# A change to a kernel

A Trainium2 kernel in raw Bass. Each change is traced through the code before it is run; then its result is given, and at the end why.

## The inputs

From the reference program:

~~~python
kernel_name = 'mk_dlrm_tower_d1_rec_r8_6a1820'
~~~

The reference program's inputs, by name, type and shape:

~~~text
dense_ctx: float32 [512, 16]
ids: int32 [512, 32]
tbl_0: float32 [125000, 32]
tbl_1: float32 [12500, 32]
tbl_2: float32 [125000, 32]
tbl_3: float32 [12500, 32]
tbl_4: float32 [125000, 32]
tbl_5: float32 [1000, 32]
tbl_6: float32 [1000, 32]
tbl_7: float32 [12500, 32]
tbl_8: float32 [1250, 32]
tbl_9: float32 [125000, 32]
tbl_10: float32 [1250, 32]
tbl_11: float32 [1250, 32]
tbl_12: float32 [1250, 32]
tbl_13: float32 [1000, 32]
tbl_14: float32 [125000, 32]
tbl_15: float32 [1250, 32]
tbl_16: float32 [125000, 32]
tbl_17: float32 [125000, 32]
tbl_18: float32 [1250, 32]
tbl_19: float32 [12500, 32]
tbl_20: float32 [1000, 32]
tbl_21: float32 [1250, 32]
tbl_22: float32 [1250, 32]
tbl_23: float32 [12500, 32]
tbl_24: float32 [12500, 32]
tbl_25: float32 [1250, 32]
tbl_26: float32 [1000, 32]
tbl_27: float32 [1000, 32]
tbl_28: float32 [12500, 32]
tbl_29: float32 [1000, 32]
tbl_30: float32 [1250, 32]
tbl_31: float32 [1000, 32]
W_top1: float32 [272, 512]
b_top1: float32 [512]
W_top2: float32 [512, 256]
b_top2: float32 [256]
W_top3: float32 [256, 1]
L0_rec_filter_0: float32 [1, 1024, 128]
L0_rec_filter_1: float32 [1, 4096, 128]
~~~

## The kernel

This version passes the check below.

~~~python
from contextlib import ExitStack
import concourse.bass as bass
from concourse import mybir
FIELDS, DIM, BATCH = 32, 32, 512
MAPS = 128
QUARTERS = 128 // FIELDS
ROWS = BATCH // QUARTERS
TILES = 4
CHUNKS = ROWS // TILES
COLS = TILES * 128
RUN = TILES * DIM
SHIFTS = 4
GROUPS = 4
SPLIT = 2
WHOLE = GROUPS - SPLIT
BANK = 512
V_SUMS = [(slice(0, FIELDS), slice(1, GROUPS)), (slice(FIELDS, 2 * FIELDS), slice(0, GROUPS)),
          (slice(2 * FIELDS, 4 * FIELDS), slice(0, GROUPS))]
HEADS = BANK // MAPS
BANKS = FIELDS // HEADS
HALF = BANKS // 2
FEEDS = HALF * HEADS
DRING, ARING = 4, 2
SEL_WIDE = 2 * 128 - QUARTERS
CTX, TOP1, TOP2 = 16, 512, 256
T1, T2 = TOP1 // 128, TOP2 // 128
W_PIECES = BANKS
W_EARLY = 5
W_PIECE = FIELDS * MAPS // W_PIECES
FOLDS = [(slice(2, 9), slice(9, 16)), (slice(2, 5), slice(5, 8)), (slice(2, 4), slice(4, 9, 4))]
WARM_UPS = 14
LEAD = 3
def dlrm_tower(nc, table, ids, dense, w0a, w0b, w0c, w1, wt1, bt1, wt2, bt2, wt3, select, identity, out):
    fp32, f32r, i32 = mybir.dt.float32, mybir.dt.float32r, mybir.dt.int32
    ALU = mybir.AluOpType
    ACT = mybir.ActivationFunctionType
    AX = mybir.AxisListType
    with ExitStack() as ctx:
        def sb(name, shape, dt=fp32):
            return ctx.enter_context(nc.sbuf_tensor(name, shape, dt))
        def sem(name):
            return ctx.enter_context(nc.semaphore(name))
        x_rows = nc.dram_tensor("x_rows", (2, 2 * FIELDS, COLS), fp32, kind="Internal").ap()
        raw_ids = sb("raw_ids", [128, ROWS + 1], i32)
        all_ids = sb("all_ids", [128, ROWS], i32)
        row_ids = [sb(f"row_ids{p}", [128, TILES], i32) for p in range(2)]
        emb = [sb(f"emb{p}", [128, RUN]) for p in range(2)]
        weigh = [sb(f"weigh{p}", [128, TILES, FIELDS]) for p in range(2)]
        x_same = [sb(f"x_same{p}", [128, COLS]) for p in range(2)]
        x_shift = [sb(f"x_shift{p}", [128, GROUPS, COLS]) for p in range(2)]
        x_last = [sb(f"x_last{p}", [3 * FIELDS, COLS]) for p in range(2)]
        z = [sb(f"z{p}", [128, GROUPS, COLS]) for p in range(2)]
        z_last = [sb(f"z_last{p}", [3 * FIELDS, COLS]) for p in range(2)]
        z_hi = sb("z_hi", [128, SPLIT, COLS], f32r)
        z_lo = sb("z_lo", [128, SPLIT, COLS], f32r)
        z_parts = [sb(f"z_parts{p}", [3 * FIELDS, COLS], f32r) for p in range(2)]
        v = sb("v", [128, GROUPS, MAPS])
        v_b = sb("v_b", [128, GROUPS, MAPS])
        v_last = sb("v_last", [3 * FIELDS, MAPS])
        v_hi = sb("v_hi", [128, SPLIT, MAPS], f32r)
        v_lo = sb("v_lo", [128, SPLIT, MAPS], f32r)
        v_parts = sb("v_parts", [3 * FIELDS, MAPS], f32r)
        cur1 = [sb(f"cur1_{p}", [128, COLS]) for p in range(2)]
        cur_hi = [sb(f"cur_hi{p}", [128, COLS], f32r) for p in range(2)]
        cur_lo = [sb(f"cur_lo{p}", [128, COLS], f32r) for p in range(2)]
        w_raw = sb("w_raw", [128, FIELDS * MAPS])
        w_hi = sb("w_hi", [128, FIELDS * MAPS], f32r)
        w_lo = sb("w_lo", [128, FIELDS * MAPS], f32r)
        part = [sb(f"part{p}", [128, TILES, 2, MAPS]) for p in range(2)]
        prod = [sb(f"prod{i}", [128, FEEDS, MAPS]) for i in range(TILES)]
        side = [sb(f"side{p}", [128, TILES, MAPS]) for p in range(2)]
        both = sb("both", [128, TILES, MAPS])
        whole = sb("whole", [128, TILES, MAPS])
        cur2_hi = [sb(f"cur2_hi{p}", [128, TILES, MAPS], f32r) for p in range(2)]
        cur2_lo = [sb(f"cur2_lo{p}", [128, TILES, MAPS], f32r) for p in range(2)]
        sel_wide = sb("sel_wide", [128, SEL_WIDE])
        sel = [sb(f"sel{p}", [128, 128], f32r) for p in range(2)]
        ident = sb("ident", [128, 128])
        pool1 = sb("pool1", [128, TILES, CHUNKS * QUARTERS])
        pool2_rows = sb("pool2_rows", [128, TILES, MAPS])
        pool2 = sb("pool2", [128, BATCH])
        ctx_sb = sb("ctx_sb", [CTX, BATCH])
        wt1_sb = sb("wt1_sb", [128, 2, TOP1])
        wt1_ctx = sb("wt1_ctx", [CTX, TOP1])
        bt1_sb = sb("bt1_sb", [128, T1])
        wt2_sb = sb("wt2_sb", [128, T1, TOP2])
        bt2_sb = sb("bt2_sb", [128, T2])
        wt3_sb = sb("wt3_sb", [128, T2])
        h1 = w_raw[:, 0:T1 * BATCH].rearrange("n (f b) -> n f b", f=T1)
        h2 = w_raw[:, T1 * BATCH:(T1 + T2) * BATCH].rearrange("n (f b) -> n f b", f=T2)
        y_sb = sb("y_sb", [1, BATCH])
        def ps(name):
            return ctx.enter_context(nc.psum_tensor(name, [128, BANK], fp32))
        t_dve = [ps(f"t_dve{r}") for r in range(DRING)]
        t_act = [ps(f"t_act{r}") for r in range(ARING)]
        acc1 = ps("acc1")
        acc_pool2 = ps("acc_pool2")
        ids_loaded, v_loaded, sel_loaded, top_loaded = (
            sem("ids_loaded"), sem("v_loaded"), sem("sel_loaded"), sem("top_loaded"))
        w_loaded = [sem(f"w_loaded{k}") for k in range(W_PIECES)]
        gathered = [sem(f"gathered{p}") for p in range(2)]
        rows_written = [sem(f"rows_written{p}") for p in range(2)]
        x_first = [sem(f"x_first{p}") for p in range(2)]
        x_rest = [sem(f"x_rest{p}") for p in range(2)]
        out_written = sem("out_written")
        ids_ready = sem("ids_ready")
        row_ids_ready = sem("row_ids_ready")
        v_ready, wh_ready, wl_ready = sem("v_ready"), sem("wh_ready"), sem("wl_ready")
        weigh_ready = sem("weigh_ready")
        z_ready = sem("z_ready")
        z_rounded = sem("z_rounded")
        pair_rounded = sem("pair_rounded")
        z_parts_ready = sem("z_parts_ready")
        z_lo_ready = sem("z_lo_ready")
        layer1_done = sem("layer1_done")
        hi_ready, cur1_ready = sem("hi_ready"), sem("cur1_ready")
        lo_ready = sem("lo_ready")
        pool1_ready = sem("pool1_ready")
        dve_bank, act_bank = sem("dve_bank"), sem("act_bank")
        added = sem("added")
        weighed = sem("weighed")
        folded = sem("folded")
        side_ready = sem("side_ready")
        summed = sem("summed")
        sel_ready = sem("sel_ready")
        cur2_hi_ready = sem("cur2_hi_ready")
        cur2_ready = sem("cur2_ready")
        pool2_done = sem("pool2_done")
        pool2_rows_ready, pool2_turned, pool2_ready = sem("pool2_rows_ready"), sem("pool2_turned"), sem("pool2_ready")
        top1_done, top2_done, top3_done = sem("top1_done"), sem("top2_done"), sem("top3_done")
        h1_ready, h2_ready, y_ready = sem("h1_ready"), sem("h2_ready"), sem("y_ready")
        block = ctx.enter_context(nc.Block())
        def wait(eng, s, value):
            if not (isinstance(value, int) and value <= 0):
                eng.wait_ge(s, value)
        def over_chunks(eng, chunk, head=2, tail=2, after_head=None):
            for c in range(head):
                chunk(c, c % 2)
            if after_head is not None:
                after_head()
            with eng.Fori(head // 2, (CHUNKS - tail) // 2) as pair:
                for parity in range(2):
                    chunk(pair * 2 + parity, parity)
            for c in range(CHUNKS - tail, CHUNKS):
                chunk(c, c % 2)
        def before(c, parity):
            return (c - parity) // 2
        @block.sync
        def _(sp):
            sp.dma_start(raw_ids[:, :], ids).then_inc(ids_loaded, 16)
            def chunk(c, p):
                turn = before(c, p) + 1
                wait(sp, layer1_done, c - 1)
                sp.wait_ge(gathered[p], turn * (16 * TILES))
                rows = x_rows[p].rearrange("h (q c) -> q h c", q=QUARTERS)
                sp.dma_start(rows[:, 0:FIELDS], emb[p][:, :]).then_inc(rows_written[p], 16)
                sp.dma_start(rows[:, FIELDS:2 * FIELDS], emb[p][:, :]).then_inc(rows_written[p], 16)
                sp.wait_ge(rows_written[p], turn * (16 * 2))
                src = x_rows[p]
                first, stride = src.offset, COLS
                sp.dma_start(x_same[p][:, :],
                             bass.AP(src.tensor, first, [[0, SHIFTS], [stride, FIELDS], [1, COLS]])).then_inc(x_first[p], 16)
                def shifted(first_group, groups):
                    return bass.AP(src.tensor, first + first_group * stride,
                                   [[GROUPS * stride, SHIFTS], [stride, FIELDS], [1, groups * COLS]])
                sp.dma_start(x_shift[p][:, 0:WHOLE, :].rearrange("p g c -> p (g c)"),
                             shifted(0, WHOLE)).then_inc(x_first[p], 16)
                sp.dma_start(x_last[p][:, :],
                             bass.AP(src.tensor, first + FIELDS // 2 * stride,
                                     [[0, 3], [stride, FIELDS], [1, COLS]])).then_inc(x_rest[p], 16)
                sp.dma_start(x_shift[p][:, WHOLE:GROUPS, :].rearrange("p g c -> p (g c)"),
                             shifted(WHOLE, SPLIT)).then_inc(x_rest[p], 16)
            def top_loads():
                sp.dma_start(ctx_sb[:, :], dense).then_inc(top_loaded, 16)
                sp.dma_start(ident[:, :], identity).then_inc(top_loaded, 16)
                sp.dma_start(wt1_sb[:, :, :], wt1[0:256, :].rearrange("(k p) n -> p k n", p=128)).then_inc(top_loaded, 16)
                sp.dma_start(wt1_ctx[:, :], wt1[256:256 + CTX, :]).then_inc(top_loaded, 16)
                sp.dma_start(bt1_sb[:, :], bt1).then_inc(top_loaded, 16)
                sp.dma_start(wt2_sb[:, :, :], wt2.rearrange("(k p) n -> p k n", p=128)).then_inc(top_loaded, 16)
                sp.dma_start(bt2_sb[:, :], bt2).then_inc(top_loaded, 16)
                sp.dma_start(wt3_sb[:, :], wt3).then_inc(top_loaded, 16)
            over_chunks(sp, chunk, after_head=top_loads)
            sp.wait_ge(y_ready, 1)
            sp.dma_start(out, y_sb[:, :]).then_inc(out_written, 16)
            sp.wait_ge(out_written, 16)
        @block.gpsimd
        def _(pool):
            def stage(c, p):
                wait(pool, rows_written[p], before(c, p) * (16 * 2))
                wait(pool, weigh_ready, c - 1)
                nc.gpsimd.tensor_copy(row_ids[p][:, :], all_ids[:, bass.ds(c * TILES, TILES)]).then_inc(row_ids_ready, 1)
            def gather(p, which):
                for i in which:
                    nc.gpsimd.indirect_dma_start(
                        emb[p][:, i * DIM:(i + 1) * DIM], None, table,
                        bass.IndirectOffsetOnAxis(ap=row_ids[p][:, i:i + 1], axis=0)).then_inc(gathered[p], 16)
            def lower_last(c, p):
                low = slice(0, FIELDS)
                pool.wait_ge(z_rounded, c + 1)
                nc.gpsimd.tensor_tensor(z_parts[p][low, :], z_last[p][low, :], z_parts[p][low, :].bitcast(fp32),
                                        ALU.subtract).then_inc(z_parts_ready, 1)
            def lower_pair(c, p):
                pool.wait_ge(pair_rounded, c)
                pool.wait_ge(layer1_done, c)
                nc.gpsimd.tensor_tensor(z_lo[:, 0, :], z[p][:, WHOLE, :], z_hi[:, 0, :].bitcast(fp32),
                                        ALU.subtract).then_inc(z_parts_ready, 1)
            def fold(c, i, p, staged=None):
                src = prod[i]
                tile = c * TILES + i
                pool.wait_ge(weighed, (tile + 1) * HALF)
                for step, (dst, other) in enumerate(FOLDS):
                    if step > 0:
                        pool.wait_ge(folded, tile * len(FOLDS) + step)
                    nc.gpsimd.tensor_tensor(src[:, dst, :], src[:, dst, :], src[:, other, :], ALU.add).then_inc(folded, 1)
                pool.wait_ge(folded, (tile + 1) * len(FOLDS))
                if i == 0:
                    wait(pool, summed, (c - 1) * 2)
                if staged is not None:
                    pool.wait_ge(row_ids_ready, staged + 1)
                nc.gpsimd.tensor_tensor(side[p][:, i, :], src[:, 2, :], src[:, 3, :], ALU.add).then_inc(side_ready, 1)
            pool.wait_ge(ids_ready, 1)
            for c in range(LEAD):
                stage(c, c % 2)
                pool.wait_ge(row_ids_ready, c + 1)
                gather(c % 2, range(TILES))
            lower_last(0, 0)
            lower_last(1, 1)
            def chunk(c, p):
                ahead = not (isinstance(c, int) and c + LEAD >= CHUNKS)
                if not (isinstance(c, int) and c + 1 >= CHUNKS):
                    lower_pair(c + 1, 1 - p)
                for i in range(TILES):
                    if ahead and i == 0:
                        stage(c + LEAD, (p + LEAD) % 2)
                    fold(c, i, p, staged=c + LEAD if ahead and i == 0 else None)
                    if ahead:
                        gather((p + LEAD) % 2, ((0,), (1,), (2, 3), ())[i])
                if not (isinstance(c, int) and c + 2 >= CHUNKS):
                    lower_last(c + 2, p)
            over_chunks(pool, chunk, tail=4)
        @block.scalar
        def _(act):
            act.dma_start(v[:, :, :], w0a).then_inc(v_loaded, 16)
            act.dma_start(v_b[:, :, :], w0b).then_inc(v_loaded, 16)
            act.dma_start(v_last[:, :], bass.AP(w0c.tensor, w0c.offset, [[0, 3], [MAPS, FIELDS], [1, MAPS]])
                          ).then_inc(v_loaded, 16)
            act.dma_start(sel_wide[:, :], select).then_inc(sel_loaded, 16)
            def load_w(k):
                w = slice(k * W_PIECE, (k + 1) * W_PIECE)
                act.dma_start(w_raw[:, w], w1[:, w]).then_inc(w_loaded[k], 16)
            def upper_w(k):
                w = slice(k * W_PIECE, (k + 1) * W_PIECE)
                act.wait_ge(w_loaded[k], 16)
                nc.scalar.activation(w_hi[:, w], w_raw[:, w], ACT.Copy).then_inc(wh_ready, 1)
            def relu1(c, p):
                act.wait_ge(layer1_done, c + 1)
                wait(act, act_bank, (c - 1) * (TILES * HALF))
                nc.scalar.activation(cur_hi[p][:, :].rearrange("m (i q d) -> m i q d", i=TILES, q=QUARTERS),
                                     acc1[:, :].rearrange("m (q i d) -> m i q d", i=TILES, q=QUARTERS),
                                     ACT.Relu).then_inc(hi_ready, 1)
                wait(act, pool1_ready, c - 1)
                nc.scalar.activation(cur1[p][:, :], acc1[:, :], ACT.Relu).then_inc(cur1_ready, 1)
            def round_last(c, p):
                act.wait_ge(z_ready, c * 3 + 2)
                wait(act, layer1_done, c - 1)
                nc.scalar.activation(z_parts[p][:, :], z_last[p][:, :], ACT.Copy).then_inc(z_rounded, 1)
            def round_pair(c, p):
                act.wait_ge(z_ready, c * 3 + 3)
                act.wait_ge(layer1_done, c)
                nc.scalar.activation(z_hi[:, :, :], z[p][:, WHOLE:GROUPS, :], ACT.Copy).then_inc(pair_rounded, 1)
            def relu2(c, p):
                act.wait_ge(summed, c * 2 + 2)
                wait(act, pool2_done, c - 1)
                nc.scalar.activation(cur2_hi[p][:, :, :], whole[:, :, :], ACT.Relu).then_inc(cur2_hi_ready, 1)
            def weigh_tile(c, i, p):
                tile = c * TILES + i
                wait(act, side_ready, tile - TILES + 1)
                wait(act, added, (tile - TILES) * FEEDS + 2)
                if i == 0:
                    act.wait_ge(weigh_ready, c + 1)
                for k in range(HALF):
                    act.wait_ge(act_bank, tile * HALF + k + 1)
                    for j in range(HEADS):
                        h = HEADS * 2 * k + j
                        last = nc.scalar.activation(prod[i][:, HEADS * k + j, :],
                                                    t_act[k % ARING][:, j * MAPS:(j + 1) * MAPS], ACT.Copy,
                                                    scale=weigh[p][:, i, h:h + 1])
                    last.then_inc(weighed, 1)
            def chunk(c, p):
                for i in range(TILES):
                    weigh_tile(c, i, p)
                    if i == 0 and isinstance(c, int) and c == 0:
                        round_last(1, 1)
                    if i == 0 and not (isinstance(c, int) and c + 1 >= CHUNKS):
                        round_pair(c + 1, 1 - p)
                    if i == 1 and not (isinstance(c, int) and c == 0):
                        relu2(c - 1, 1 - p)
                    if i == 1 and not (isinstance(c, int) and c + 1 >= CHUNKS):
                        relu1(c + 1, 1 - p)
                    if i == 2 and not (isinstance(c, int) and c + 2 >= CHUNKS):
                        round_last(c + 2, p)
            for k in range(W_EARLY):
                load_w(k)
            for k in range(W_EARLY):
                upper_w(k)
            act.wait_ge(x_rest[0], 16 * 2)
            for k in range(W_EARLY, W_PIECES):
                load_w(k)
            round_last(0, 0)
            upper_w(W_EARLY)
            relu1(0, 0)
            for k in range(W_EARLY + 1, W_PIECES):
                upper_w(k)
            over_chunks(act, chunk)
            relu2(CHUNKS - 1, (CHUNKS - 1) % 2)
            act.wait_ge(top_loaded, 16 * 8)
            for f in range(T1):
                act.wait_ge(top1_done, f + 1)
                nc.scalar.activation(h1[:, f, :], t_dve[f][:, :], ACT.Relu, bias=bt1_sb[:, f:f + 1]).then_inc(h1_ready, 1)
            for f in range(T2):
                act.wait_ge(top2_done, f + 1)
                nc.scalar.activation(h2[:, f, :], t_act[f][:, :], ACT.Relu, bias=bt2_sb[:, f:f + 1]).then_inc(h2_ready, 1)
            act.wait_ge(top3_done, 1)
            nc.scalar.activation(y_sb[:, :], acc1[0:1, :], ACT.Copy).then_inc(y_ready, 1)
        @block.vector
        def _(dve):
            dve.wait_ge(ids_loaded, 16)
            nc.vector.tensor_tensor(all_ids[:, :], raw_ids[:, 0:ROWS], raw_ids[:, ROWS:ROWS + 1].to_broadcast([128, ROWS]),
                                    ALU.add).then_inc(ids_ready, 1)
            def transpose(c, p):
                dve.wait_ge(gathered[p], (before(c, p) + 1) * (16 * TILES))
                wait(dve, weighed, (c - 1) * (TILES * HALF))
                wait(dve, added, (c - 1) * (TILES * FEEDS))
                nc.vector.transpose(weigh[p][:, :, :].rearrange("p i h -> p (i h)"), emb[p][:, :]).then_inc(weigh_ready, 1)
            def products(c, p, which):
                turn = before(c, p) + 1
                if which == 0:
                    dve.wait_ge(x_first[p], turn * (16 * 2))
                    wait(dve, layer1_done, c - 1)
                elif which == 2:
                    dve.wait_ge(x_rest[p], turn * (16 * 2))
                if which < 2:
                    g = slice(which * 2, which * 2 + 2)
                    nc.vector.tensor_tensor(z[p][:, g, :], x_shift[p][:, g, :],
                                            x_same[p][:, None, :].to_broadcast([128, 2, COLS]),
                                            ALU.mult).then_inc(z_ready, 1)
                else:
                    nc.vector.tensor_tensor(z_last[p][:, :], x_last[p][:, :], x_same[p][0:3 * FIELDS, :],
                                            ALU.mult).then_inc(z_ready, 1)
            def lower_pair(c, p):
                dve.wait_ge(pair_rounded, c)
                dve.wait_ge(layer1_done, c)
                nc.vector.tensor_tensor(z_lo[:, 1, :], z[p][:, WHOLE + 1, :], z_hi[:, 1, :].bitcast(fp32),
                                        ALU.subtract).then_inc(z_lo_ready, 1)
            def lower(c, p):
                dve.wait_ge(cur1_ready, c + 1)
                wait(dve, act_bank, (c - 1) * (TILES * HALF))
                nc.vector.tensor_tensor(
                    cur_lo[p][:, :].rearrange("m (i q d) -> m i q d", i=TILES, q=QUARTERS),
                    cur1[p][:, :].rearrange("m (q i d) -> m i q d", i=TILES, q=QUARTERS),
                    cur_hi[p][:, :].bitcast(fp32).rearrange("m (i q d) -> m i q d", i=TILES, q=QUARTERS),
                    ALU.subtract).then_inc(lo_ready, 1)
            def pooling1(c, p):
                dst = pool1[:, :, bass.ds(c * QUARTERS, QUARTERS)]
                nc.vector.tensor_reduce(dst.rearrange("m i q -> m q i"),
                                        cur1[p][:, :].rearrange("m (q i d) -> m q i d", i=TILES, q=QUARTERS),
                                        AX.X, ALU.add).then_inc(pool1_ready, 1)
            def add_tile(c, i, p):
                tile = c * TILES + i
                if i == 0:
                    wait(dve, summed, (c - 1) * 2)
                    dve.wait_ge(weigh_ready, c + 1)
                for k in range(HALF):
                    dve.wait_ge(dve_bank, tile * HALF + k + 1)
                    for j in range(HEADS):
                        h, step = HEADS * (2 * k + 1) + j, HEADS * k + j
                        src = t_dve[k % DRING][:, j * MAPS:(j + 1) * MAPS]
                        dst = part[p][:, i, step % 2, :]
                        w = weigh[p][:, i, h:h + 1]
                        if step < 2:
                            if step == 0:
                                dve.wait_ge(weighed, tile * HALF + 1)
                            nc.vector.scalar_tensor_tensor(dst, src, w, prod[i][:, step, :],
                                                           ALU.mult, ALU.add).then_inc(added, 1)
                        else:
                            dve.wait_ge(added, tile * FEEDS + step - 1)
                            nc.vector.scalar_tensor_tensor(dst, src, w, dst, ALU.mult, ALU.add).then_inc(added, 1)
            def finish(c, p):
                dve.wait_ge(added, (c + 1) * (TILES * FEEDS))
                nc.vector.tensor_tensor(both[:, :, :], part[p][:, :, 0, :], part[p][:, :, 1, :], ALU.add).then_inc(summed, 1)
                dve.wait_ge(side_ready, (c + 1) * TILES)
                dve.wait_ge(summed, c * 2 + 1)
                wait(dve, cur2_hi_ready, c)
                nc.vector.tensor_tensor(whole[:, :, :], both[:, :, :], side[p][:, :, :], ALU.add).then_inc(summed, 1)
            def lower2(c, p):
                dve.wait_ge(summed, c * 2 + 2)
                dve.wait_ge(cur2_hi_ready, c + 1)
                wait(dve, pool2_done, c - 1)
                nc.vector.scalar_tensor_tensor(cur2_lo[p][:, :, :], whole[:, :, :], 0.0,
                                               cur2_hi[p][:, :, :].bitcast(fp32), ALU.max,
                                               ALU.subtract).then_inc(cur2_ready, 1)
            def place(c, p):
                wait(dve, pool2_done, c - 1)
                nc.vector.tensor_copy(sel[p][:, :], sel_wide[:, bass.ds(c * -QUARTERS + (CHUNKS - 1) * QUARTERS, 128)]
                                      ).then_inc(sel_ready, 1)
            dve.wait_ge(v_loaded, 48)
            for rows, groups in V_SUMS:
                nc.vector.tensor_tensor(v[rows, groups, :], v[rows, groups, :], v_b[rows, groups, :],
                                        ALU.add).then_inc(v_ready, 1)
            nc.vector.tensor_copy(v_parts[:, :], v_last[:, :]).then_inc(v_ready, 1)
            low = slice(2 * FIELDS, 3 * FIELDS)
            dve.wait_ge(v_ready, len(V_SUMS) + 1)
            nc.vector.tensor_tensor(v_parts[low, :], v_last[low, :], v_parts[low, :].bitcast(fp32),
                                    ALU.subtract).then_inc(v_ready, 1)
            nc.vector.tensor_copy(v_hi[:, :, :], v[:, WHOLE:GROUPS, :]).then_inc(v_ready, 1)
            dve.wait_ge(v_ready, len(V_SUMS) + 3)
            nc.vector.tensor_tensor(v_lo[:, :, :], v[:, WHOLE:GROUPS, :], v_hi[:, :, :].bitcast(fp32),
                                    ALU.subtract).then_inc(v_ready, 1)
            dve.wait_ge(sel_loaded, 16)
            transpose(0, 0)
            def lower_w(k):
                w = slice(k * W_PIECE, (k + 1) * W_PIECE)
                dve.wait_ge(wh_ready, k + 1)
                nc.vector.tensor_tensor(w_lo[:, w], w_raw[:, w], w_hi[:, w].bitcast(fp32), ALU.subtract).then_inc(wl_ready, 1)
            for k in range(W_EARLY):
                lower_w(k)
            for which in (0, 2, 1):
                products(0, 0, which)
            lower_w(W_EARLY)
            lower(0, 0)
            for k in range(W_EARLY + 1, W_PIECES):
                lower_w(k)
            pooling1(0, 0)
            for which in (0, 2, 1):
                products(1, 1, which)
            def chunk(c, p):
                fixed = isinstance(c, int)
                more1, more2 = not (fixed and c + 1 >= CHUNKS), not (fixed and c + 2 >= CHUNKS)
                if more1:
                    transpose(c + 1, 1 - p)
                add_tile(c, 0, p)
                if more1:
                    lower_pair(c + 1, 1 - p)
                if not (fixed and c == 0):
                    finish(c - 1, 1 - p)
                add_tile(c, 1, p)
                if not (fixed and c == 0):
                    lower2(c - 1, 1 - p)
                if more2:
                    products(c + 2, p, 0)
                    products(c + 2, p, 2)
                add_tile(c, 2, p)
                if more1:
                    lower(c + 1, 1 - p)
                    pooling1(c + 1, 1 - p)
                place(c, p)
                add_tile(c, 3, p)
                if more2:
                    products(c + 2, p, 1)
            over_chunks(dve, chunk)
            finish(CHUNKS - 1, (CHUNKS - 1) % 2)
            lower2(CHUNKS - 1, (CHUNKS - 1) % 2)
            dve.wait_ge(pool2_done, CHUNKS)
            nc.vector.tensor_copy(pool2_rows[:, :, :].rearrange("p i n -> p (i n)"), acc_pool2[:, :]).then_inc(pool2_rows_ready, 1)
            dve.wait_ge(pool2_turned, 1)
            nc.vector.tensor_copy(pool2[:, :], t_act[0][:, :]).then_inc(pool2_ready, 1)
        @block.tensor
        def _(pe):
            def layer1(c, p, groups):
                if groups[0] == 0:
                    wait(pe, lo_ready, c)
                    wait(pe, cur1_ready, c)
                for g in groups:
                    if g < WHOLE or (g < GROUPS and isinstance(c, int) and c == 0):
                        if g == 0:
                            pe.wait_ge(z_ready, c * 3 + 1)
                        elif g == WHOLE:
                            pe.wait_ge(z_ready, 3)
                        nc.tensor.matmul(acc1[:, :], v[:, g, :], z[p][:, g, :], start=g == 0, stop=False)
                    elif g < GROUPS:
                        k = g - WHOLE
                        if k == 0:
                            pe.wait_ge(z_parts_ready, c * 2 + 1)
                        else:
                            pe.wait_ge(z_lo_ready, c)
                        nc.tensor.matmul(acc1[:, :], v_hi[:, k, :], z_hi[:, k, :], start=False, stop=False)
                        nc.tensor.matmul(acc1[:, :], v_lo[:, k, :], z_hi[:, k, :], start=False, stop=False)
                        nc.tensor.matmul(acc1[:, :], v_hi[:, k, :], z_lo[:, k, :], start=False, stop=False)
                    else:
                        pe.wait_ge(z_parts_ready, c * 2 + 1)
                        nc.tensor.matmul(acc1[:, :], v_parts[:, :], z_parts[p][:, :], start=False,
                                         stop=True).then_inc(layer1_done, 1)
            def layer2(c, i, p):
                tile = c * TILES + i
                cols = slice(i * 128, (i + 1) * 128)
                if i == 0:
                    pe.wait_ge(hi_ready, c + 1)
                    pe.wait_ge(lo_ready, c + 1)
                for k in range(BANKS):
                    if isinstance(c, int) and c == 0 and i == 0:
                        pe.wait_ge(wl_ready, k + 1)
                    n = tile * HALF + k // 2
                    if k % 2 == 1:
                        bank, done = t_dve[(k // 2) % DRING], dve_bank
                        wait(pe, added, (n - DRING + 1) * HEADS)
                    else:
                        bank, done = t_act[(k // 2) % ARING], act_bank
                        wait(pe, weighed, n - ARING + 1)
                    w = slice(k * BANK, (k + 1) * BANK)
                    nc.tensor.matmul(bank[:, :], cur_hi[p][:, cols], w_hi[:, w], start=True, stop=False)
                    nc.tensor.matmul(bank[:, :], cur_hi[p][:, cols], w_lo[:, w], start=False, stop=False)
                    nc.tensor.matmul(bank[:, :], cur_lo[p][:, cols], w_hi[:, w], start=False, stop=True).then_inc(done, 1)
            def pooling(c, p):
                pe.wait_ge(cur2_ready, c + 1)
                pe.wait_ge(sel_ready, c + 1)
                first, last = isinstance(c, int) and c == 0, isinstance(c, int) and c == CHUNKS - 1
                nc.tensor.matmul(acc_pool2[:, :], sel[p][:, :], cur2_hi[p][:, :, :].rearrange("p i n -> p (i n)"),
                                 start=first, stop=False)
                nc.tensor.matmul(acc_pool2[:, :], sel[p][:, :], cur2_lo[p][:, :, :].rearrange("p i n -> p (i n)"),
                                 start=False, stop=last).then_inc(pool2_done, 1)
            pe.wait_ge(wh_ready, HEADS)
            pe.wait_ge(rows_written[0], 16 * 2)
            for _ in range(WARM_UPS):
                nc.tensor.matmul(acc1[:, :], w_hi[:, 0:128], w_hi[:, 0:BANK], start=True, stop=True)
            pe.wait_ge(v_ready, len(V_SUMS) + 4)
            layer1(0, 0, range(GROUPS + 1))
            def chunk(c, p):
                fixed = isinstance(c, int)
                more = not (fixed and c + 1 >= CHUNKS)
                layer2(c, 0, p)
                if more:
                    layer1(c + 1, 1 - p, range(0, 2))
                layer2(c, 1, p)
                if more:
                    layer1(c + 1, 1 - p, range(2, GROUPS + 1))
                layer2(c, 2, p)
                if not (fixed and c == 0):
                    pooling(c - 1, 1 - p)
                layer2(c, 3, p)
            over_chunks(pe, chunk)
            pe.wait_ge(top_loaded, 16 * 8)
            pe.wait_ge(pool1_ready, CHUNKS)
            for f in range(T1):
                pe.wait_ge(added, (CHUNKS * TILES * HALF - DRING + f + 1) * HEADS)
                rows = slice(f * 128, (f + 1) * 128)
                nc.tensor.matmul(t_dve[f][:, :], wt1_ctx[:, rows], ctx_sb[:, :], start=True, stop=False)
                nc.tensor.matmul(t_dve[f][:, :], wt1_sb[:, 0, rows], pool1[:, :, :].rearrange("n i x -> n (i x)"),
                                 start=False, stop=False)
            pooling(CHUNKS - 1, (CHUNKS - 1) % 2)
            pe.wait_ge(weighed, CHUNKS * TILES * HALF)
            pe.wait_ge(pool2_rows_ready, 1)
            for i in range(TILES):
                last = nc.tensor.transpose(t_act[0][:, i * 128:(i + 1) * 128], pool2_rows[:, i, :], ident[:, :])
            last.then_inc(pool2_turned, 1)
            pe.wait_ge(pool2_ready, 1)
            for f in range(T1):
                nc.tensor.matmul(t_dve[f][:, :], wt1_sb[:, 1, f * 128:(f + 1) * 128], pool2[:, :], start=False,
                                 stop=True).then_inc(top1_done, 1)
            for k in range(T1):
                pe.wait_ge(h1_ready, k + 1)
                for f in range(T2):
                    last = nc.tensor.matmul(t_act[f][:, :], wt2_sb[:, k, f * 128:(f + 1) * 128], h1[:, k, :],
                                            start=k == 0, stop=k == T1 - 1)
                    if k == T1 - 1:
                        last.then_inc(top2_done, 1)
            for k in range(T2):
                pe.wait_ge(h2_ready, k + 1)
                last = nc.tensor.matmul(acc1[0:1, :], wt3_sb[:, k:k + 1], h2[:, k, :], start=k == 0, stop=k == T2 - 1)
            last.then_inc(top3_done, 1)
def kernel(**inputs):
    import numpy as np
    import concourse.bacc as bacc
    from concourse import mybir
    from concourse.bass_utils import run_bass_kernel_spmd
    def host(name):
        return np.asarray(inputs[name])
    tables = [host(f"tbl_{f}") for f in range(FIELDS)]
    starts = np.concatenate([[0], np.cumsum([t.shape[0] for t in tables])[:-1]]).astype(np.int32)
    shift, field = np.arange(SHIFTS * GROUPS)[:, None], np.arange(FIELDS)[None, :]
    w0 = host("L0_rec_filter_0").reshape(FIELDS, FIELDS, MAPS)
    def by_group(a):
        return a.reshape(SHIFTS, GROUPS, FIELDS, MAPS).transpose(0, 2, 1, 3).reshape(128, GROUPS, MAPS)
    arrays = {
        "table": np.concatenate(tables),
        "ids": np.concatenate([host("ids").reshape(QUARTERS, ROWS, FIELDS).transpose(0, 2, 1).reshape(128, ROWS),
                               np.tile(starts, QUARTERS)[:, None]], axis=1),
        "dense": host("dense_ctx").reshape(QUARTERS, CHUNKS, TILES, CTX).transpose(3, 2, 1, 0).reshape(CTX, BATCH),
        "w0a": by_group(w0[field, (field + shift) % FIELDS]),
        "w0b": by_group(w0[(field + shift) % FIELDS, field]),
        "w0c": w0[np.arange(FIELDS), (np.arange(FIELDS) + FIELDS // 2) % FIELDS],
        "w1": host("L0_rec_filter_1").reshape(FIELDS, MAPS, MAPS).transpose(1, 0, 2).reshape(MAPS, FIELDS * MAPS),
        "wt1": host("W_top1"),
        "bt1": host("b_top1").reshape(T1, 128).T,
        "wt2": host("W_top2"),
        "bt2": host("b_top2").reshape(T2, 128).T,
        "wt3": host("W_top3").reshape(T2, 128).T,
        "select": np.pad(np.repeat(np.eye(QUARTERS, dtype=np.float32), DIM, axis=0),
                         ((0, 0), (128 - QUARTERS, 128 - QUARTERS))),
        "identity": np.eye(128, dtype=np.float32),
    }
    nc = bacc.Bacc("TRN2", target_bir_lowering=False, num_devices=1)
    given, args = {}, []
    for name, a in arrays.items():
        a = np.ascontiguousarray(a)
        given[f"{name}_dram"] = a
        args.append(nc.dram_tensor(f"{name}_dram", a.shape, mybir.dt.from_np(a.dtype), kind="ExternalInput").ap())
    args.append(nc.dram_tensor("y_dram", (1, BATCH), mybir.dt.float32, kind="ExternalOutput").ap())
    dlrm_tower(nc, *args)
    result = run_bass_kernel_spmd(nc, [given], core_ids=[0])
    y = result.results[0]["y_dram"]
    return y.reshape(TILES, CHUNKS, QUARTERS).transpose(2, 1, 0).reshape(BATCH, 1)
~~~

## The check

Each version is built for the chip and then run in the instruction-level simulator with its race detector on. The run must end, and the outputs must be finite and agree with the reference within bounds. A version can fail by a data race, a semaphore race, a deadlock, NaN or inf, wrong values, a read of memory that it has not written, or a refusal by the build. The simulator fills memory that was never written with NaN and refuses most reads of bytes that still belong to an earlier tile. The race detector takes semaphore waits and drains, with what follows from them, as order. Queue order serves between TensorE's matmuls and transposes, except in the row-tile case below; on another engine it does not order a compute instruction's write after an earlier compute instruction's read, whatever the distance. It also counts as data races, when nothing orders them, two engines on one PSUM bank and 32-partition quadrant, reads included; two matmuls from different row tiles of one tiling mode into one bank and quadrant; and two Pool instructions in which different Q7 cores both read or both write the same 16 partitions, the cores being counted from each operand's start partition. A wait on an engine's compute instruction covers its earlier compute instructions. Most reads of SBUF or PSUM bytes last written under another tensor's name are refused, padding included.

## Change 1, to the kernel above

~~~diff
--- before.py
+++ after.py
@@ -69,7 +69,6 @@
         part = [sb(f"part{p}", [128, TILES, 2, MAPS]) for p in range(2)]
         prod = [sb(f"prod{i}", [128, FEEDS, MAPS]) for i in range(TILES)]
         side = [sb(f"side{p}", [128, TILES, MAPS]) for p in range(2)]
-        both = sb("both", [128, TILES, MAPS])
         whole = sb("whole", [128, TILES, MAPS])
         cur2_hi = [sb(f"cur2_hi{p}", [128, TILES, MAPS], f32r) for p in range(2)]
         cur2_lo = [sb(f"cur2_lo{p}", [128, TILES, MAPS], f32r) for p in range(2)]
@@ -77,17 +76,21 @@
         sel = [sb(f"sel{p}", [128, 128], f32r) for p in range(2)]
         ident = sb("ident", [128, 128])
         pool1 = sb("pool1", [128, TILES, CHUNKS * QUARTERS])
-        pool2_rows = sb("pool2_rows", [128, TILES, MAPS])
-        pool2 = sb("pool2", [128, BATCH])
         ctx_sb = sb("ctx_sb", [CTX, BATCH])
-        wt1_sb = sb("wt1_sb", [128, 2, TOP1])
         wt1_ctx = sb("wt1_ctx", [CTX, TOP1])
         bt1_sb = sb("bt1_sb", [128, T1])
-        wt2_sb = sb("wt2_sb", [128, T1, TOP2])
         bt2_sb = sb("bt2_sb", [128, T2])
         wt3_sb = sb("wt3_sb", [128, T2])
-        h1 = w_raw[:, 0:T1 * BATCH].rearrange("n (f b) -> n f b", f=T1)
-        h2 = w_raw[:, T1 * BATCH:(T1 + T2) * BATCH].rearrange("n (f b) -> n f b", f=T2)
+        wt1_hi, wt1_lo = sb("wt1_hi", [128, 2, TOP1], f32r), sb("wt1_lo", [128, 2, TOP1], f32r)
+        wt2_hi, wt2_lo = sb("wt2_hi", [128, T1, TOP2], f32r), sb("wt2_lo", [128, T1, TOP2], f32r)
+        wt1_raw = w_raw[:, 0:2 * TOP1].rearrange("p (k n) -> p k n", k=2)
+        wt2_raw = w_raw[:, 2 * TOP1:2 * TOP1 + T1 * TOP2].rearrange("p (k n) -> p k n", k=T1)
+        h2 = w_raw[:, 2 * TOP1 + T1 * TOP2:2 * TOP1 + T1 * TOP2 + T2 * BATCH].rearrange("n (f b) -> n f b", f=T2)
+        pool1_hi, pool1_lo = z_hi[:, 0, :], z_lo[:, 0, :]
+        pool2_rows = x_same[0].rearrange("x (i n) -> x i n", i=TILES)
+        h1 = z[0]
+        h1_hi, h1_lo = (w[:, 0:T1 * BATCH].rearrange("n (f b) -> n f b", f=T1) for w in (w_hi, w_lo))
+        pool2_hi, pool2_lo = (w[:, T1 * BATCH:(T1 + 1) * BATCH] for w in (w_hi, w_lo))
         y_sb = sb("y_sb", [1, BATCH])
         def ps(name):
             return ctx.enter_context(nc.psum_tensor(name, [128, BANK], fp32))
@@ -126,9 +129,15 @@
         cur2_hi_ready = sem("cur2_hi_ready")
         cur2_ready = sem("cur2_ready")
         pool2_done = sem("pool2_done")
-        pool2_rows_ready, pool2_turned, pool2_ready = sem("pool2_rows_ready"), sem("pool2_turned"), sem("pool2_ready")
+        pool2_rows_ready = sem("pool2_rows_ready")
+        pool2_turned = sem("pool2_turned")
+        pool2_hi_ready, pool2_lo_ready = sem("pool2_hi_ready"), sem("pool2_lo_ready")
+        top_parts_ready = sem("top_parts_ready")
+        last_side_ready = sem("last_side_ready")
+        h1_hi_ready = sem("h1_hi_ready")
+        h1_steps = sem("h1_steps")
         top1_done, top2_done, top3_done = sem("top1_done"), sem("top2_done"), sem("top3_done")
-        h1_ready, h2_ready, y_ready = sem("h1_ready"), sem("h2_ready"), sem("y_ready")
+        h2_ready, y_ready = sem("h2_ready"), sem("y_ready")
         block = ctx.enter_context(nc.Block())
         def wait(eng, s, value):
             if not (isinstance(value, int) and value <= 0):
@@ -171,12 +180,13 @@
                 sp.dma_start(x_shift[p][:, WHOLE:GROUPS, :].rearrange("p g c -> p (g c)"),
                              shifted(WHOLE, SPLIT)).then_inc(x_rest[p], 16)
             def top_loads():
+                sp.wait_ge(wl_ready, W_PIECES)
                 sp.dma_start(ctx_sb[:, :], dense).then_inc(top_loaded, 16)
                 sp.dma_start(ident[:, :], identity).then_inc(top_loaded, 16)
-                sp.dma_start(wt1_sb[:, :, :], wt1[0:256, :].rearrange("(k p) n -> p k n", p=128)).then_inc(top_loaded, 16)
+                sp.dma_start(wt1_raw, wt1[0:256, :].rearrange("(k p) n -> p k n", p=128)).then_inc(top_loaded, 16)
                 sp.dma_start(wt1_ctx[:, :], wt1[256:256 + CTX, :]).then_inc(top_loaded, 16)
                 sp.dma_start(bt1_sb[:, :], bt1).then_inc(top_loaded, 16)
-                sp.dma_start(wt2_sb[:, :, :], wt2.rearrange("(k p) n -> p k n", p=128)).then_inc(top_loaded, 16)
+                sp.dma_start(wt2_raw, wt2.rearrange("(k p) n -> p k n", p=128)).then_inc(top_loaded, 16)
                 sp.dma_start(bt2_sb[:, :], bt2).then_inc(top_loaded, 16)
                 sp.dma_start(wt3_sb[:, :], wt3).then_inc(top_loaded, 16)
             over_chunks(sp, chunk, after_head=top_loads)
@@ -218,6 +228,10 @@
                 if staged is not None:
                     pool.wait_ge(row_ids_ready, staged + 1)
                 nc.gpsimd.tensor_tensor(side[p][:, i, :], src[:, 2, :], src[:, 3, :], ALU.add).then_inc(side_ready, 1)
+            def split_top(raw, hi, lo, done):
+                nc.gpsimd.tensor_copy(hi, raw).then_inc(top_parts_ready, 1)
+                pool.wait_ge(top_parts_ready, done + 1)
+                nc.gpsimd.tensor_tensor(lo, raw, hi.bitcast(fp32), ALU.subtract).then_inc(top_parts_ready, 1)
             pool.wait_ge(ids_ready, 1)
             for c in range(LEAD):
                 stage(c, c % 2)
@@ -229,7 +243,18 @@
                 ahead = not (isinstance(c, int) and c + LEAD >= CHUNKS)
                 if not (isinstance(c, int) and c + 1 >= CHUNKS):
                     lower_pair(c + 1, 1 - p)
+                if isinstance(c, int) and c == CHUNKS - LEAD:
+                    pool.wait_ge(top_loaded, 16 * 8)
+                    split_top(wt1_raw, wt1_hi[:, :, :], wt1_lo[:, :, :], 0)
+                if isinstance(c, int) and c == CHUNKS - 2:
+                    split_top(wt2_raw, wt2_hi[:, :, :], wt2_lo[:, :, :], 2)
+                if isinstance(c, int) and c == CHUNKS - 1:
+                    pool.wait_ge(layer1_done, CHUNKS)
+                    pool.wait_ge(pool1_ready, CHUNKS)
+                    split_top(pool1[:, :, :].rearrange("n i x -> n (i x)"), pool1_hi, pool1_lo, 4)
                 for i in range(TILES):
+                    if isinstance(c, int) and c * TILES + i == CHUNKS * TILES - 1:
+                        continue
                     if ahead and i == 0:
                         stage(c + LEAD, (p + LEAD) % 2)
                     fold(c, i, p, staged=c + LEAD if ahead and i == 0 else None)
@@ -313,10 +338,16 @@
                 upper_w(k)
             over_chunks(act, chunk)
             relu2(CHUNKS - 1, (CHUNKS - 1) % 2)
+            act.wait_ge(pool2_done, CHUNKS)
+            half = slice(0, TILES // 2)
+            nc.scalar.activation(pool2_rows[:, half, :], acc_pool2[:, :].rearrange("x (i n) -> x i n", i=TILES)[:, half, :],
+                                 ACT.Copy).then_inc(pool2_rows_ready, 1)
+            act.wait_ge(pool2_turned, 1)
+            nc.scalar.activation(pool2_hi, t_act[0][:, :], ACT.Copy).then_inc(pool2_hi_ready, 1)
             act.wait_ge(top_loaded, 16 * 8)
             for f in range(T1):
                 act.wait_ge(top1_done, f + 1)
-                nc.scalar.activation(h1[:, f, :], t_dve[f][:, :], ACT.Relu, bias=bt1_sb[:, f:f + 1]).then_inc(h1_ready, 1)
+                nc.scalar.activation(h1_hi[:, f, :], t_dve[f][:, :], ACT.Relu, bias=bt1_sb[:, f:f + 1]).then_inc(h1_hi_ready, 1)
             for f in range(T2):
                 act.wait_ge(top2_done, f + 1)
                 nc.scalar.activation(h2[:, f, :], t_act[f][:, :], ACT.Relu, bias=bt2_sb[:, f:f + 1]).then_inc(h2_ready, 1)
@@ -385,13 +416,23 @@
                         else:
                             dve.wait_ge(added, tile * FEEDS + step - 1)
                             nc.vector.scalar_tensor_tensor(dst, src, w, dst, ALU.mult, ALU.add).then_inc(added, 1)
+            def last_side(p):
+                dve.wait_ge(weighed, CHUNKS * TILES * HALF)
+                nc.vector.tensor_reduce(side[p][:, TILES - 1, :], prod[TILES - 1][:, 2:FEEDS, :].rearrange("x h n -> x n h"),
+                                        AX.X, ALU.add).then_inc(last_side_ready, 1)
             def finish(c, p):
                 dve.wait_ge(added, (c + 1) * (TILES * FEEDS))
-                nc.vector.tensor_tensor(both[:, :, :], part[p][:, :, 0, :], part[p][:, :, 1, :], ALU.add).then_inc(summed, 1)
-                dve.wait_ge(side_ready, (c + 1) * TILES)
+                wait(dve, cur2_hi_ready, c)
+                wait(dve, cur2_ready, c)
+                nc.vector.tensor_tensor(whole[:, :, :], part[p][:, :, 0, :], part[p][:, :, 1, :], ALU.add).then_inc(summed, 1)
+                if isinstance(c, int) and c == CHUNKS - 1:
+                    dve.wait_ge(side_ready, CHUNKS * TILES - 1)
+                    last_side(p)
+                    dve.wait_ge(last_side_ready, 1)
+                else:
+                    dve.wait_ge(side_ready, (c + 1) * TILES)
                 dve.wait_ge(summed, c * 2 + 1)
-                wait(dve, cur2_hi_ready, c)
-                nc.vector.tensor_tensor(whole[:, :, :], both[:, :, :], side[p][:, :, :], ALU.add).then_inc(summed, 1)
+                nc.vector.tensor_tensor(whole[:, :, :], whole[:, :, :], side[p][:, :, :], ALU.add).then_inc(summed, 1)
             def lower2(c, p):
                 dve.wait_ge(summed, c * 2 + 2)
                 dve.wait_ge(cur2_hi_ready, c + 1)
@@ -461,9 +502,21 @@
             finish(CHUNKS - 1, (CHUNKS - 1) % 2)
             lower2(CHUNKS - 1, (CHUNKS - 1) % 2)
             dve.wait_ge(pool2_done, CHUNKS)
-            nc.vector.tensor_copy(pool2_rows[:, :, :].rearrange("p i n -> p (i n)"), acc_pool2[:, :]).then_inc(pool2_rows_ready, 1)
+            half = slice(TILES // 2, TILES)
+            nc.vector.tensor_copy(pool2_rows[:, half, :], acc_pool2[:, :].rearrange("x (i n) -> x i n", i=TILES)[:, half, :]
+                                  ).then_inc(pool2_rows_ready, 1)
             dve.wait_ge(pool2_turned, 1)
-            nc.vector.tensor_copy(pool2[:, :], t_act[0][:, :]).then_inc(pool2_ready, 1)
+            dve.wait_ge(pool2_hi_ready, 1)
+            nc.vector.tensor_tensor(pool2_lo, t_act[0][:, :], pool2_hi.bitcast(fp32), ALU.subtract).then_inc(pool2_lo_ready, 1)
+            dve.wait_ge(top_loaded, 16 * 8)
+            for f in range(T1):
+                dve.wait_ge(top1_done, f + 1)
+                nc.vector.tensor_scalar(h1[:, f, :], t_dve[f][:, :], bt1_sb[:, f:f + 1], 0.0, ALU.add, ALU.max
+                                        ).then_inc(h1_steps, 1)
+                dve.wait_ge(h1_steps, 2 * f + 1)
+                dve.wait_ge(h1_hi_ready, f + 1)
+                nc.vector.tensor_tensor(h1_lo[:, f, :], h1[:, f, :], h1_hi[:, f, :].bitcast(fp32), ALU.subtract
+                                        ).then_inc(h1_steps, 1)
         @block.tensor
         def _(pe):
             def layer1(c, p, groups):
@@ -539,28 +592,37 @@
                 layer2(c, 3, p)
             over_chunks(pe, chunk)
             pe.wait_ge(top_loaded, 16 * 8)
-            pe.wait_ge(pool1_ready, CHUNKS)
+            pe.wait_ge(top_parts_ready, 2 * 3)
             for f in range(T1):
                 pe.wait_ge(added, (CHUNKS * TILES * HALF - DRING + f + 1) * HEADS)
                 rows = slice(f * 128, (f + 1) * 128)
                 nc.tensor.matmul(t_dve[f][:, :], wt1_ctx[:, rows], ctx_sb[:, :], start=True, stop=False)
-                nc.tensor.matmul(t_dve[f][:, :], wt1_sb[:, 0, rows], pool1[:, :, :].rearrange("n i x -> n (i x)"),
-                                 start=False, stop=False)
+                for w, x in ((wt1_hi, pool1_hi), (wt1_lo, pool1_hi), (wt1_hi, pool1_lo)):
+                    nc.tensor.matmul(t_dve[f][:, :], w[:, 0, rows], x, start=False, stop=False)
             pooling(CHUNKS - 1, (CHUNKS - 1) % 2)
             pe.wait_ge(weighed, CHUNKS * TILES * HALF)
-            pe.wait_ge(pool2_rows_ready, 1)
+            pe.wait_ge(pool2_rows_ready, 2)
             for i in range(TILES):
                 last = nc.tensor.transpose(t_act[0][:, i * 128:(i + 1) * 128], pool2_rows[:, i, :], ident[:, :])
             last.then_inc(pool2_turned, 1)
-            pe.wait_ge(pool2_ready, 1)
+            pe.wait_ge(pool2_hi_ready, 1)
             for f in range(T1):
-                nc.tensor.matmul(t_dve[f][:, :], wt1_sb[:, 1, f * 128:(f + 1) * 128], pool2[:, :], start=False,
+                for w in (wt1_hi, wt1_lo):
+                    nc.tensor.matmul(t_dve[f][:, :], w[:, 1, f * 128:(f + 1) * 128], pool2_hi, start=False, stop=False)
+            pe.wait_ge(pool2_lo_ready, 1)
+            for f in range(T1):
+                nc.tensor.matmul(t_dve[f][:, :], wt1_hi[:, 1, f * 128:(f + 1) * 128], pool2_lo, start=False,
                                  stop=True).then_inc(top1_done, 1)
             for k in range(T1):
-                pe.wait_ge(h1_ready, k + 1)
+                pe.wait_ge(h1_hi_ready, k + 1)
                 for f in range(T2):
-                    last = nc.tensor.matmul(t_act[f][:, :], wt2_sb[:, k, f * 128:(f + 1) * 128], h1[:, k, :],
-                                            start=k == 0, stop=k == T1 - 1)
+                    for w in (wt2_hi, wt2_lo):
+                        nc.tensor.matmul(t_act[f][:, :], w[:, k, f * 128:(f + 1) * 128], h1_hi[:, k, :],
+                                         start=k == 0 and w is wt2_hi, stop=False)
+                pe.wait_ge(h1_steps, 2 * k + 2)
+                for f in range(T2):
+                    last = nc.tensor.matmul(t_act[f][:, :], wt2_hi[:, k, f * 128:(f + 1) * 128], h1_lo[:, k, :],
+                                            start=False, stop=k == T1 - 1)
                     if k == T1 - 1:
                         last.then_inc(top2_done, 1)
             for k in range(T2):
~~~

### Trace

1. Hunks in diff order.
- Buffers: `both`, `pool2_rows`, `pool2`, `wt1_sb`, `wt2_sb` go. `wt1_hi/lo` and `wt2_hi/lo` (f32r) arrive. `wt1_raw`, `wt2_raw`, `h2` alias `w_raw`; `pool1_hi/lo` alias `z_hi`/`z_lo`; `pool2_rows` aliases `x_same[0]`; `h1` is `z[0]`; `h1_hi/lo` and `pool2_hi/lo` alias `w_hi`/`w_lo`.
- Semaphores: `pool2_hi_ready`, `pool2_lo_ready`, `top_parts_ready`, `last_side_ready`, `h1_hi_ready`, `h1_steps` are new.
- SP: `top_loads` waits for `wl_ready` and loads into `w_raw`.
- Pool: `split_top` in chunks 29, 30, 31; the last fold is skipped.
- ACT tail: copies half of `acc_pool2`, makes `pool2_hi`, writes `h1_hi`.
- DVE: `last_side`, in-place `whole`, other half of `acc_pool2`, `pool2_lo`, `h1`, `h1_lo`.
- PE tail: three-term f32r products for the top layers.

2. Does SBUF still fit? CHUNKS is 32, FEEDS 16. Removed: 2048·3 + 4096·2 = 14336 bytes. Added: 4096·4 = 16384 bytes. Sum per partition: ids, emb, weigh 3108; `x_same`, `x_shift`, `x_last` 24576; `z`, `z_last` 20480; z parts 12288; the v buffers 7168; the cur1 family 12288; the w buffers 49152; `part` 8192; `prod` 32768; `side` 4096; `whole` 2048; cur2 8192; selectors 2032; `ident` 512; `pool1` 2048; `ctx_sb`, `wt1_ctx` 4096; small 32; top parts 16384; `y_sb` 2048. That gives 211508. The Trainium skill's SBUF page gives about 208 KiB usable, 212992 bytes. It fits with about 1,300 bytes to spare, enough for small alignment padding.

3. Can the top loads overwrite weights still in use, or block SP? `sp.wait_ge(wl_ready, W_PIECES)` asks for 8. DVE raises `wl_ready` once per `lower_w`, each after `wh_ready` k+1, so both readers of `w_raw` are finished at 8. SP stands after chunks 0 and 1. The DVE prologue needs `cur1_ready` 1 and ACT needs `x_rest[0]` 32, both fed by SP chunk 0. No cycle. `w_raw` columns: 0–1023 wt1, 1024–2047 wt2, 2048–3071 h2, disjoint.

4. Do the Pool splits run at the right time? `over_chunks(pool, chunk, tail=4)` makes 28–31 Python ints, so 29, 30, 31 match. `top_parts_ready`: copy 1, wait 1, subtract 2; then 3, wait 3, 4; then 5, wait 5, 6. PE waits for 6. For `z_hi[:, 0, :]` in chunk 31, `layer1_done` 32 follows PE's wait on `z_parts_ready` 63, which is exactly lower_last 0–31 (32) plus lower_pair 1–31 (31). Earlier reads by Pool and PE are therefore ordered before the overwrite. `pool1_ready` 32 comes from DVE chunk 30, which of the folds needs only those up to chunk 29. Closed.

5. Is the last side sum right and ordered? The folds add slots 2..15: 2:9 += 9:16, 2:5 += 5:8, 2:4 += slots 4 and 8, then 2+3. `tensor_reduce` over `2:FEEDS` sums the same 14 slots. It waits for `weighed` 512, all ACT writes. The old read of `side[1]` in `finish(29)` raised `summed` 60; `cur2_hi_ready` 31 rests on `summed` 62, so that write after read is ordered. `side_ready` reaches 127, the value waited for.

6. Does in-place `whole` race? Its first write in `finish(c)` waits for `cur2_hi_ready` c and `cur2_ready` c, covering relu2(c-1) and lower2(c-1). For c = 1 both were raised in the previous chunk; for c = 31 `cur2_ready` 31 comes from lower2(30) in chunk 31. The second add waits for `summed` 2c+1. `part` is reused only after `summed` (c-1)*2. Clean and without a cycle.

7. How is `acc_pool2` evacuated? ACT: `act.wait_ge(pool2_done, CHUNKS)`, then an activation reading columns 0–255 on 128 partitions. DVE: `dve.wait_ge(pool2_done, CHUNKS)`, then a `tensor_copy` reading columns 256–511 on 128 partitions. `acc_pool2` is [128, 512] fp32, 2048 bytes, one bank. Is there an order between the two? Before its read, ACT has waited for `summed` 64 (in relu2) and `pool2_done` 32. DVE has waited for `cur2_hi_ready` 32 (in lower2) and `pool2_done` 32. Neither of these follows from the other engine's bank read. Both reads raise `pool2_rows_ready`, and only PE waits for it (2). So two engines read one bank in all four quadrants, unordered. The Trainium skill's PSUM page says ACT and DVE reads of one bank and quadrant at once collide, disjoint columns included; the check counts reads too. This does not close.

8. Does the next shared bank repeat it? For `t_act[0]`, DVE waits for `pool2_hi_ready` 1, raised by the ACT read, so that pair is ordered. For `t_dve[f]`, ACT waits for `top1_done` f+1 and DVE waits for `top1_done` f+1; DVE reads the bank in `tensor_scalar` before its wait on `h1_hi_ready` f+1. At f = 0 both read `t_dve[0]` with nothing between them. A second conflict, met later.

9. Remaining tail. `pool2_hi` and `h1_hi` overwrite `w_hi` after `pool2_turned` and `top1_done`, behind all layer2 matmuls in PE order. `h1_steps` waits are 2f+1 on DVE and 2k+2 on PE, matching two increments per f. `t_act[f]` for f = 0 is reused at top 2 after `h1_hi_ready` and the `pool2_lo_ready` wait, so DVE's read is finished. The algebra hi·hi + lo·hi + hi·lo is complete, and no hang appears.

10. Weighing: space, aliases, counts and the last fold hold. The unordered ACT and DVE reads of `acc_pool2` exist on every schedule, since both start from the same `pool2_done` value, and come before the `t_dve[f]` pair. The forecast is a data race through a PSUM bank conflict.

Verdict before the run: it fails with a data race (chance of passing: 4 in 100).

### Result

The version failed with a data race.

~~~text
PsumBankConflict: PSUM bank conflict (core 0): Activation READ(acc_pool2) and the earlier DVE READ(acc_pool2) both use PSUM bank 7, partitions 0-31, and nothing orders them: the earlier instruction is DVE instruction #2417 and engine Activation is only synchronized with DVE instructions through #2416.
Prior Instruction I-3000 : DVE TensorCopy wait:S[pool2_done]>=32 out=[dt.float32@x_same0_set+256:[[512, 128], [1, 256]]] in=[dt.float32@acc_pool2_set+256:[[512, 128], [1, 256]]]  update:S[pool2_rows_ready]++1
Current Instruction I-1520 : ACT Activation wait:S[pool2_done]>=32 out=[dt.float32@x_same0_set:[[512, 128], [1, 256]]] in=[dt.float32@acc_pool2_set:[[512, 128], [1, 256]], 0, 1, 0] func=ActivationFunctionType.Copy  update:S[pool2_rows_ready]++1
~~~

## Trying a fix

Step 7 found this: `acc_pool2` is bank 7, and I-1520 and I-3000 both start at `pool2_done` 32. Step 8 names the same slip on `t_dve[f]`. Each DVE read needs a wait on ACT's: `pool2_rows_ready` 1, and `h1_hi_ready` f + 1 moved ahead of `tensor_scalar`.

~~~diff
--- before.py
+++ after.py
@@ -504,4 +504,5 @@
             dve.wait_ge(pool2_done, CHUNKS)
             half = slice(TILES // 2, TILES)
+            dve.wait_ge(pool2_rows_ready, 1)
             nc.vector.tensor_copy(pool2_rows[:, half, :], acc_pool2[:, :].rearrange("x (i n) -> x i n", i=TILES)[:, half, :]
                                   ).then_inc(pool2_rows_ready, 1)
@@ -512,8 +513,8 @@
             for f in range(T1):
                 dve.wait_ge(top1_done, f + 1)
+                dve.wait_ge(h1_hi_ready, f + 1)
                 nc.vector.tensor_scalar(h1[:, f, :], t_dve[f][:, :], bt1_sb[:, f:f + 1], 0.0, ALU.add, ALU.max
                                         ).then_inc(h1_steps, 1)
                 dve.wait_ge(h1_steps, 2 * f + 1)
-                dve.wait_ge(h1_hi_ready, f + 1)
                 nc.vector.tensor_tensor(h1_lo[:, f, :], h1[:, f, :], h1_hi[:, f, :].bitcast(fp32), ALU.subtract
                                         ).then_inc(h1_steps, 1)
~~~

DVE cannot raise `pool2_rows_ready` before its own wait, so the first increment can only be ACT's, and PE still counts 2. ACT's `h1_hi` activations wait only for `top1_done`, so the moved wait closes no cycle. No space or count changes. The remaining risk is a fault hidden so far in the aliased buffers or in the numbers of the split top layers; the printed waits appear to cover the aliases, so a pass is likely. Chance of passing: 85 in 100.

The patched version passed the check.

The run confirms that both pairs of reads are now ordered for the checker and that the waits close no cycle; the patched version was not run on a chip. It cures the fault, but gives up the overlap of the two `acc_pool2` half copies and of the two `t_dve[f]` reads. Letting ACT wait for DVE's half copy would serve as well. Neither hunk was tested alone, so the need for the second rests on the code.

## Why change 1 failed

The deciding rule is in the check's statement: two engines on one PSUM bank and 32-partition quadrant need an order, reads included. A common wait on the producer gives none. Before the change DVE alone read `acc_pool2`, and ACT alone read `t_dve[f]` in the tail.

A chip would be harmed if the reads overlap. The Trainium skill's PSUM page reports ScalarE and VectorE reads of one bank and quadrant raising `PSUM_COLLISION` and mostly returning wrong data, at disjoint columns too. This kernel on a chip: not run.

The trace in hindsight. Step 7 decided it and holds: it named the exact pair and the missing wait before the run. Step 8 also holds on the printed code.

Step 8's pair was not reported, because the run stopped at the first conflict. The patched version orders it too, so its pass does not show what the check would have said of that pair alone.

The failing message alone leaves step 9 and the values of steps 3 to 6 open. The patched version keeps those aliases, splits and counts, so its pass settles for the checker that they fit, finish and agree with the reference within bounds.

To carry over. When a PSUM evacuation is split between ACT and DVE, or both read the same matmul result, check that the two reads are in different banks or 32-partition quadrants, or that waits, direct or through a chain, order one after the other. A common wait on the producer and disjoint columns of one bank give no order.
